# A change to a kernel

A Trainium2 kernel in Tile for eight cores. Each change is traced through the code before it is run; then its result is given, and at the end why.

## The inputs

From the reference program:

~~~python
kernel_name = 'mk_cond_resid_d2_seqx_r4_fb6a28'
~~~

The reference program's inputs, by name, type and shape, before any split over the cores:

~~~text
x: bfloat16 [4, 512, 256]
cond_1024: bfloat16 [4, 256]
L0_cond_w_q: bfloat16 [256, 256]
L0_cond_b_q: bfloat16 [256]
L0_cond_w_k: bfloat16 [256, 256]
L0_cond_b_k: bfloat16 [256]
L0_cond_w_v: bfloat16 [256, 256]
L0_cond_b_v: bfloat16 [256]
L0_cond_w_o: bfloat16 [256, 256]
L0_cond_b_o: bfloat16 [256]
L0_cond_w_f1: bfloat16 [256, 1024]
L0_cond_b_f1: bfloat16 [1024]
L0_cond_w_f2: bfloat16 [1024, 256]
L0_cond_b_f2: bfloat16 [256]
L0_cond_w_ada: bfloat16 [256, 1536]
L0_cond_b_ada: bfloat16 [1536]
L1_cond_Wx: bfloat16 [256, 1024]
L1_cond_Wh: bfloat16 [256, 1024]
L1_cond_b: bfloat16 [1024]
~~~

## The kernel

This version passes the check below. Parts that the changes do not touch are left out, as marked.

~~~python
import math
import concourse.bass as bass
from concourse import mybir
AF = mybir.ActivationFunctionType
ALU = mybir.AluOpType
AX = mybir.AxisListType
F32 = mybir.dt.float32
BF = mybir.dt.bfloat16
N_ITER = 10
LAG = 3
NCH = 4
def _beta(a, b):
    return math.exp(math.lgamma(a) + math.lgamma(b) - math.lgamma(a + b))
RATIO = _beta(8.0, 0.5) / _beta(128.0, 0.5)
EPS = 1e-7
MAXT = 1.0 - 1e-05
CLIP = 0.5 * math.log((1.0 + MAXT) / (1.0 - MAXT))
# ... lines 18 to 20 left out
def kernel(tc, ins, outs):
    nc = tc.nc
    V, A, P, G = nc.vector, nc.scalar, nc.tensor, nc.gpsimd
# ... lines 24 to 27 left out
    es = contextlib.ExitStack()
    es2 = contextlib.ExitStack()
    sb = es.enter_context(tc.sbuf_pool(name="sb", bufs=1))
    def T(shape, dt, name):
        return sb.tile(shape, dt, name=name)
    nc.scalar.preload_act_table_set("natural_log_exp_and_others")
    xb = T([128, 4, 256], BF, "xb")
    x_own = ins["x"][0, bass.ds(par * 256, 256), :].rearrange("(j p) d -> p j d", p=128)
    x_oth = ins["x"][0, bass.ds((1 - par) * 256, 256), :].rearrange("(j p) d -> p j d", p=128)
    condT = T([128, 2], BF, "condT")
    w_ada = T([128, 2, 1536], BF, "w_ada")
    b_ada = T([1, 1536], BF, "b_ada")
    wqkv = T([128, 2, 768], BF, "wqkv")
    bqkv = T([1, 768], BF, "bqkv")
    wo = T([128, 2, 256], BF, "wo")
    bo = T([1, 256], BF, "bo")
    wf1 = T([128, 2, 1024], BF, "wf1")
    bf1 = [T([4, 128], BF, f"bf1{j}") for j in range(2)]
    wf2 = T([128, 8, 256], BF, "wf2")
    bf2 = T([1, 256], BF, "bf2")
# ... lines 48 to 54 left out
    nc.sync.dma_start(out=xb[:, 0:2, :], in_=x_own)
    nc.scalar.dma_start(out=xb[:, 2:4, :], in_=x_oth)
    with nc.allow_non_contiguous_dma(reason="small transposed vector"):
        nc.scalar.dma_start(out=condT[:], in_=ins["cond_1024"].rearrange("o (k p) -> p (o k)", p=128))
    nc.scalar.dma_start(out=b_ada[:], in_=row("L0_cond_b_ada"))
    nc.sync.dma_start(out=w_ada[:, :, 0:512], in_=kview("L0_cond_w_ada")[:, :, 0:512])
    for n, nm in enumerate(["q", "k", "v"]):
        nc.sync.dma_start(out=wqkv[:, :, n * 256:(n + 1) * 256], in_=kview("L0_cond_w_" + nm))
    for n, nm in enumerate(["q", "k", "v"]):
        nc.sync.dma_start(out=bqkv[:, n * 256:(n + 1) * 256], in_=row("L0_cond_b_" + nm))
    nc.sync.dma_start(out=w_ada[:, :, 512:1536], in_=kview("L0_cond_w_ada")[:, :, 512:1536])
    for dst, nm in ((bo, "L0_cond_b_o"), (bf2, "L0_cond_b_f2")):
        nc.sync.dma_start(out=dst[:], in_=row(nm))
    for dst, nm in ((bf1, "L0_cond_b_f1"), (bx, "L1_cond_b")):
        for j in range(2):
            nc.sync.dma_start(out=dst[j][:], in_=ins[nm].rearrange("(b r p) -> b r p", b=2, p=128)[j])
    for dst, nm in ((wo, "L0_cond_w_o"), (wf1, "L0_cond_w_f1"), (wf2, "L0_cond_w_f2"), (wx, "L1_cond_Wx"), (wh, "L1_cond_Wh")):
        nc.sync.dma_start(out=dst[:], in_=kview(nm))
    ident = T([128, 128], BF, "ident")
    ones = T([128, 256], BF, "ones")
    tiny = T([128, 1], F32, "tiny")
    lfloor = T([128, 1], F32, "lfloor")
    V.memset(ones[:], 1.0)
    G.memset(tiny[:], EPS * EPS)
    G.memset(lfloor[:], 2.0 * math.log(EPS))
    G.memset(ident[:], 1.0)
    G.affine_select(out=ident[:], in_=ident[:], pattern=[[1, 128]], base=0, channel_multiplier=-1,
                    compare_op=ALU.is_equal, fill=0.0)
    block = {}
    for w in (128, 64):
        bl = block[w] = T([4, 4 * w], BF, f"block{w}")
        G.memset(bl[:], 1.0)
        G.affine_select(out=bl[:], in_=bl[:], pattern=[[1, 4 * w]], base=0, channel_multiplier=-w, compare_op=ALU.is_ge, fill=0.0)
        G.affine_select(out=bl[:], in_=bl[:], pattern=[[-1, 4 * w]], base=w - 1, channel_multiplier=w, compare_op=ALU.is_ge, fill=0.0)
    pads = [T([128, 16, 32], BF, f"pad{i}") for i in range(6)]
    vaug = [T([128, 16, 17], BF, f"vaug{t}") for t in range(4)]
    for i in (0, 2, 1, 3, 4, 5):
        G.memset(pads[i][:], 0.0)
    for i in range(2, 6):
        G.memset(pads[i][:, :, 16:17], 1.0)
    for t in range(4):
        G.memset(vaug[t][:, :, 16:17], 1.0)
    cnt = [0]
    ET = mybir.EngineType
    def small(n, nm="s"):
        cnt[0] += 1
        return T([128, n], F32, f"{nm}{cnt[0]}")
    def act(o, i, f, **kw):
        return A.activation(o, i, f, **kw)
    def inv_norm(S, n, scale):
        r = small(n, "iv")
        act(r[:], S, AF.Ln, bias=tiny[:], scale=scale)
        act(r[:], r[:], AF.Exp, scale=-0.5)
        return r
    def clip_scale(S, n):
        r = inv_norm(S, n, 1.0 / (CLIP * CLIP))
        V.tensor_scalar(out=r[:], in0=r[:], scalar1=1.0, scalar2=None, op0=ALU.min)
        return r
    junk = T([128, 2048], BF, "junk")
    jk = [0]
    def sumsq(src, dst, w=256):
        o = 256 * (jk[0] % 8)
        jk[0] += 1
        act(junk[:, o:o + w], src, AF.Square, accum_out=dst)
    def log_layernorm_y(Sx, mean, var, n):
        L, nn, l1, l2 = small(n, "L"), small(n, "n"), small(n, "la"), small(n, "lb")
        act(L[:], Sx, AF.Ln, bias=tiny[:])
        yield
        act(nn[:], L[:], AF.Exp, scale=0.5)
        yield
        V.tensor_scalar(out=nn[:], in0=nn[:], scalar1=EPS, scalar2=MAXT, op0=ALU.max, op1=ALU.min)
        yield
        act(l1[:], nn[:], AF.Ln, bias=1.0)
        yield
        act(l2[:], nn[:], AF.Ln, bias=1.0, scale=-1.0)
        yield
        V.tensor_tensor(out=l1[:], in0=l1[:], in1=l2[:], op=ALU.subtract)
        yield
        V.reciprocal(l1[:], l1[:])
        yield
        w, rs = small(n, "w"), small(n, "rs")
        V.scalar_tensor_tensor(out=w[:], in0=l1[:], scalar=4e-6, in1=l1[:], op0=ALU.mult, op1=ALU.mult)
        yield
        V.scalar_tensor_tensor(out=w[:], in0=Sx, scalar=EPS * EPS, in1=w[:], op0=ALU.max, op1=ALU.mult)
        yield
        V.tensor_tensor(out=w[:], in0=w[:], in1=var, op=ALU.add)
        yield
        act(w[:], w[:], AF.Ln)
        yield
        act(rs[:], w[:], AF.Exp, scale=-0.5)
        yield
        return rs
    def run(gen):
        while True:
            try:
                next(gen)
            except StopIteration as e:
                return e.value
    def log_layernorm(*a):
        return run(log_layernorm_y(*a))
    x1f = [T([128, 256], F32, f"x1f{t}") for t in range(2)]
    x1T = [T([128, 2, 128], BF, f"x1T{t}") for t in range(2)]
    Sx = T([128, 4], F32, "Sx")
    adaB = [T([128, 2, 256], BF, f"ada{n}") for n in range(3)]
# ... lines 159 to 262 stand in the diff
        nn, l1, l2, w = small(1, "n"), small(1, "la"), small(1, "lb"), small(1, "w")
        act(nn[:], S, AF.Ln, bias=tiny[:])
        act(nn[:], nn[:], AF.Exp, scale=0.5)
        yield
        V.tensor_scalar(out=nn[:], in0=nn[:], scalar1=EPS, scalar2=MAXT, op0=ALU.max, op1=ALU.min)
        act(l1[:], nn[:], AF.Ln, bias=1.0)
        act(l2[:], nn[:], AF.Ln, bias=1.0, scale=-1.0)
        yield
        V.tensor_tensor(out=l1[:], in0=l1[:], in1=l2[:], op=ALU.subtract)
        yield
        V.reciprocal(l1[:], l1[:])
        yield
        V.scalar_tensor_tensor(out=w[:], in0=l1[:], scalar=4e-6, in1=l1[:], op0=ALU.mult, op1=ALU.mult)
        yield
        V.scalar_tensor_tensor(out=w[:], in0=S, scalar=EPS * EPS, in1=w[:], op0=ALU.max, op1=ALU.mult)
        yield
        return w
    def mobius(t, lin, pre, biasB, gB, xgv, xbase, S_base, dsts, add=None, sumsq_out=None):
        ol, go, xa = [T([128, 256], F32, f"{nm}{cnt[0]}_{t}") for nm in ("ol", "go", "xal")]
        jk2 = T([128, 256], F32, f"jk2_{cnt[0]}_{t}")
        S, xg, om = small(2, "S"), small(1, "xg"), small(1, "om")
        V.scalar_tensor_tensor(out=ol[:], in0=lin, scalar=pre, in1=biasB, op0=ALU.mult, op1=ALU.add)
        sumsq(ol[:], S[:, 0:1])
        yield
        V.tensor_tensor(out=go[:], in0=ol[:], in1=gB, op=ALU.mult)
        sumsq(go[:], S[:, 1:2])
        yield
        V.scalar_tensor_tensor(out=jk2[:], in0=ol[:], scalar=1.0, in1=xgv, op0=ALU.mult, op1=ALU.mult, accum_out=xg[:])
        yield
        L, d, n2, W = small(2, "L"), small(1, "d"), small(1, "n2"), small(1, "W")
        act(L[:], S[:], AF.Ln, bias=tiny[:])
        V.tensor_scalar(out=om[:], in0=S_base, scalar1=-0.5, scalar2=0.5, op0=ALU.mult, op1=ALU.add)
        yield
        V.tensor_scalar(out=d[:], in0=L[:, 0:1], scalar1=-2.0 * math.log(CLIP), scalar2=0.0, op0=ALU.add, op1=ALU.max)
        yield
        V.scalar_tensor_tensor(out=n2[:], in0=L[:, 1:2], scalar=d[:], in1=lfloor[:], op0=ALU.subtract, op1=ALU.max)
        na, e, th, ty, rc = small(1, "na"), small(1, "e"), small(1, "th"), small(1, "ty"), small(1, "rc")
        act(na[:], n2[:], AF.Exp, scale=0.5)
        act(e[:], na[:], AF.Exp, scale=-2.0)
        yield
        V.tensor_tensor(out=d[:], in0=d[:], in1=n2[:], op=ALU.add)
        act(W[:], d[:], AF.Exp, scale=-0.5)
        yield
        V.tensor_scalar(out=rc[:], in0=e[:], scalar1=1.0, scalar2=None, op0=ALU.add)
        V.tensor_scalar(out=th[:], in0=e[:], scalar1=-1.0, scalar2=1.0, op0=ALU.mult, op1=ALU.add)
        yield
        V.reciprocal(rc[:], rc[:])
        A1, y2h, den, q = small(1, "A1"), small(1, "y2h"), small(1, "den"), small(1, "q")
        V.tensor_tensor(out=xg[:], in0=xg[:], in1=W[:], op=ALU.mult)
        yield
        V.tensor_tensor(out=th[:], in0=th[:], in1=rc[:], op=ALU.mult)
        yield
        V.scalar_tensor_tensor(out=y2h[:], in0=th[:], scalar=0.5, in1=th[:], op0=ALU.mult, op1=ALU.mult)
        V.tensor_scalar(out=A1[:], in0=th[:], scalar1=xg[:], scalar2=0.5, op0=ALU.mult, op1=ALU.add)
        V.tensor_tensor(out=q[:], in0=y2h[:], in1=S_base, op=ALU.mult)
        V.scalar_tensor_tensor(out=ty[:], in0=W[:], scalar=th[:], in1=om[:], op0=ALU.mult, op1=ALU.mult)
        yield
        V.tensor_scalar(out=den[:], in0=A1[:], scalar1=q[:], scalar2=0.5 * EPS, op0=ALU.add, op1=ALU.max)
        yield
        V.reciprocal(den[:], den[:])
        V.tensor_tensor(out=A1[:], in0=A1[:], in1=y2h[:], op=ALU.add)
        yield
        al, be = small(1, "al"), small(1, "be")
        V.tensor_tensor(out=al[:], in0=A1[:], in1=den[:], op=ALU.mult)
        V.tensor_tensor(out=be[:], in0=ty[:], in1=den[:], op=ALU.mult)
        if sumsq_out is not None:
            V.tensor_scalar(out=q[:], in0=S_base, scalar1=0.5, scalar2=-0.5, op0=ALU.mult, op1=ALU.add)
            V.tensor_scalar(out=q[:], in0=q[:], scalar1=A1[:], scalar2=0.0, op0=ALU.add, op1=ALU.max)
            V.tensor_tensor(out=sumsq_out, in0=q[:], in1=den[:], op=ALU.mult)
        if add is None:
            act(xa[:], xbase, AF.Identity, scale=al[:])
        else:
            V.scalar_tensor_tensor(out=xa[:], in0=xbase, scalar=al[:], in1=add, op0=ALU.mult, op1=ALU.add)
        for dst in dsts:
# ... lines 337 to 346 stand in the diff
        V.tensor_scalar(out=r[:], in0=r[:], scalar1=1.0, scalar2=None, op0=ALU.min)
        yield
# ... lines 349 to 355 stand in the diff
        act(sqo[:], o[:, :, 0:16], AF.Square)
        V.tensor_tensor(out=ro2[:], in0=ro[:], in1=ro[:], op=ALU.mult)
        yield
        V.tensor_reduce(out=red[:], in_=sqo[:], axis=AX.X, op=ALU.add)
        yield
        V.tensor_tensor(out=ro2[:], in0=red[:], in1=ro2[:], op=ALU.mult)
        r = inv_norm(ro2[:], 16, (RATIO / CLIP) ** 2)
        yield
        V.scalar_tensor_tensor(out=F[:], in0=r[:], scalar=1.0 / RATIO, in1=ro[:], op0=ALU.min, op1=ALU.mult)
        yield
        tb = T([128, 16, 16], BF, f"tb{t}")
        V.tensor_tensor(out=tb[:], in0=o[:, :, 0:16], in1=F[:].unsqueeze(2).to_broadcast([128, 16, 16]), op=ALU.mult)
        tT = T([128, 2, 128], BF, f"tT{t}")
        transposed(pool, tb[:].rearrange("p h d -> p (h d)"), tT)
        yield
        F2, St, jj = small(16, "F2"), small(1, "St"), small(16, "jj")
        V.tensor_tensor(out=F2[:], in0=F[:], in1=F[:], op=ALU.mult)
        V.scalar_tensor_tensor(out=jj[:], in0=F2[:], scalar=1.0, in1=red[:], op0=ALU.mult, op1=ALU.mult, accum_out=St[:])
# ... lines 374 to 383 stand in the diff
        xg1 = T([128, 256], F32, f"xg1{t}")
        G.tensor_tensor(out=xg1[:], in0=xa[:], in1=adaB[2][:, 1, :], op=ALU.mult)
        V.bn_aggr(out=mv2[:], in_=st[:])
        rs2 = small(1, "rs")
        act(rs2[:], w[:], AF.Ln, bias=mv2[:, 1:2])
        act(rs2[:], rs2[:], AF.Exp, scale=-0.5)
        V.scalar_tensor_tensor(out=y[:], in0=xa[:], scalar=mv2[:, 0:1], in1=adaB[2][:, 0, :], op0=ALU.subtract, op1=ALU.mult)
        yield
        Su2, ub = small(1, "Su"), T([128, 256], BF, f"ub{t}")
        V.scalar_tensor_tensor(out=y[:], in0=y[:], scalar=rs2[:], in1=adaB[1][:, 1, :], op0=ALU.mult, op1=ALU.add)
        sumsq(y[:], Su2[:])
        yield
        cs2 = yield from clip_scale_y(Su2[:], 1)
        V.tensor_scalar(out=ub[:], in0=y[:], scalar1=cs2[:], scalar2=None, op0=ALU.mult)
        uT = T([128, 2, 128], BF, f"uT{t}")
        transposed(pool, ub, uT)
        yield
        f1T = [T([128, 4, 128], BF, f"f1T{t}{j}") for j in range(2)]
# ... lines 402 to 432 stand in the diff
        sts, pTs = {}, {}
        NH = 32
        def hd(k):
# ... lines 436 to 453 stand in the diff
                    P.matmul(sts[kk - k][:, kt, :], kT[32 * h:32 * h + 32, g, kt, :], qTa[t][g][32 * h:32 * h + 32, :], start=True, stop=True)
            if nxt is not None:
# ... lines 456 to 471 stand in the diff
                score_max(k + 1)
            nxt = hd(k - 4)[:2] if k >= 4 and k % 4 == 0 and k <= NH else None
            if 6 <= k < NH + 6:
                probs(k - 6, nxt)
            if k >= 8:
                weighted(k - 8)
# ... lines 478 to 483 stand in the diff
                for _ in range(2 if k < NH else 4):
# ... lines 485 to 491 stand in the diff
                P.matmul(acc[c][b].rearrange("p g h n -> p (g h n)"), bx[b][:], block[64][:], start=(b == 0), stop=False,
                         skip_group_check=True)
        def gate_mms(c, w, rhs, ncol):
            for b in range(2):
                for gi in range(2):
                    for hf in range(2):
                        c0 = (2 * b + gi) * 256 + hf * 128
                        for k in range(2):
                            P.matmul(acc[c][b][:, gi, hf, 0:ncol], w[:, k, c0:c0 + 128], rhs(k), start=False, stop=False,
                                     skip_group_check=True)
        def xw(t):
            for c in range(t * NCH // 2, (t + 1) * NCH // 2):
                gate_mms(c, wx, lambda k: x1T[t][:, k, (c * n) % 128:(c * n) % 128 + n], n)
        done = 0
        while posts:
            for p in list(posts):
                try:
                    next(p)
                except StopIteration:
                    posts.remove(p)
                    xw(done)
                    done += 1
    W = n + 1
    ev = T([128, 8, 512], BF, "ev")
    if True:
        HD = [T([128, 257, 2], BF, f"HD{p}") for p in range(2)]
        Hb = [[T([128, n, 2], BF, f"H{p}{c}") for c in range(NCH)] for p in range(2)]
        Hf = T([128, 256, 2], BF, "Hf")
        IF = [T([128, 2, 2, W], BF, f"IF{c}") for c in range(NCH)]
        D1 = [T([128, 2, W], BF, f"D1{c}") for c in range(NCH)]
        C = [T([128, 2, W], F32, f"C{c}") for c in range(NCH)]
        GG = [T([128, 2, n], BF, f"GG{c}") for c in range(NCH)]
        OO = [T([128, n, 2], BF, f"OO{c}") for c in range(NCH)]
        TC = [T([128, n, 2], BF, f"TC{c}") for c in range(NCH)]
        for c in range(NCH):
            G.memset(IF[c][:], 0.0)
            G.memset(D1[c][:], 0.0)
        EV = [T([128, 9, 4], F32, f"EV{k}") for k in range(N_ITER - LAG + 1)]
        SD = [T([128, 4], F32, f"SD{k}") for k in range(N_ITER)]
        G.memset(EV[0][:], 0.0)
        for k in range(N_ITER - LAG + 1):
            if k:
                G.memset(EV[k][:, 8, 2:4], 0.0)
            G.tensor_copy(EV[k][:, 8, 0:2], condT[:])
        gpid = nc.gpsimd.partition_id()
        gpar = gpid % 2
        idx = nc.s_assert_within(nc.gpsimd.snap(8 + gpar * (gpid - 9)), 0, 8)
        def bnd(k, lo):
            return EV[k][:, bass.ds(idx, 1), lo:lo + 2].rearrange("p o c -> p (o c)")
        def hview(c, p, last):
            return Hf[:, c * n:(c + 1) * n, :] if last else Hb[p][c][:]
        NX = N_ITER - LAG
        cc = es2.enter_context(tc.collective(replica_groups=[list(range(8))], shared_outs=[EV[k + 1][:, 0:8, :] for k in range(NX)] + [ev[:]],
                                             sems=NX + 1))
        with tc.manual_schedule(engines={ET.Pool}):
            G.tensor_copy(HD[0][:, 0, :], bnd(0, 0))
            G.tensor_copy(D1[0][:, :, 0], bnd(0, 2))
            incs = {}
            NS = N_ITER * NCH
            cur = 0
            for s in range(N_ITER * NCH + 2):
                it, c = divmod(s, NCH)
                live = it < N_ITER
                pit, pcn = divmod(s - 1, NCH)
                if live:
                    if it == 0:
                        if c == 0:
                            gate_mms(c, wh, lambda k: HD[0][:, 0:1, k], 1)
                    else:
                        gate_mms(c, wh, lambda k: HD[it % 2][:, c * n:(c + 1) * n, k], n)
                    if c:
                        G.tensor_copy(D1[c][:, :, 0], C[c - 1][:, :, W - 1])
                    act(IF[c][:, :, :, 1:W], acc[c][0], AF.Sigmoid)
                    act(GG[c][:], acc[c][1][:, 1], AF.Tanh)
                if 1 <= s <= NS:
                    act(TC[pcn][:].rearrange("p n h -> p h n"), C[pcn][:, :, 1:W], AF.Tanh)
                if live:
                    act(OO[c][:].rearrange("p n h -> p h n"), acc[c][1][:, 0], AF.Sigmoid)
                    V.tensor_tensor(out=D1[c][:, :, 1:W], in0=IF[c][:, 0, :, 1:W], in1=GG[c][:], op=ALU.mult)
                if s >= 2:
                    qit, qc = divmod(s - 2, NCH)
                    if qit < N_ITER - 1:
                        hd = HD[(qit + 1) % 2][:, qc * n + 1:(qc + 1) * n + 1, :]
                        hv = hview(qc, qit % 2, False)
                        if qit == 0:
                            V.tensor_copy(hd, hv)
                        else:
                            V.tensor_tensor(out=hd, in0=hv, in1=hview(qc, 1 - qit % 2, False), op=ALU.subtract)
                if live:
                    V.tensor_tensor_scan(C[c][:].rearrange("p a b -> p (a b)"), IF[c][:, 1].rearrange("p a b -> p (a b)"),
                                         D1[c][:].rearrange("p a b -> p (a b)"), initial=0.0, op0=ALU.mult, op1=ALU.add)
                if 1 <= s <= NS:
                    V.tensor_tensor(out=hview(pcn, pit % 2, pit == N_ITER - 1), in0=OO[pcn][:], in1=TC[pcn][:], op=ALU.mult)
                if live and c == 1 and 1 <= it <= NX:
                    j = it - 1
                    G.tensor_copy(SD[j][:, 0:2], Hb[j % 2][NCH - 1][:, n - 1, :])
                    G.tensor_copy(SD[j][:, 2:4], C[NCH - 1][:, :, W - 1])
                    incs[j] = cc.remote_dma_broadcast_einops(EV[it][:, 0:8, :], SD[j][:], remote_sem=cc.sems[j], repeat="R p f -> S p R f")
                if live and c == 2 and it + 1 < N_ITER:
                    src = max(it + 2 - LAG, 0)
                    hb = HD[(it + 1) % 2][:, 0, :]
                    if src != cur:
                        cc.wait_inc(cc.sems[src - 1], incs[src - 1], acquire=[EV[src][:, 0:8, :]])
                        G.tensor_tensor(out=hb, in0=bnd(src, 0), in1=bnd(cur, 0), op=ALU.subtract)
                        G.tensor_copy(D1[0][:, :, 0], bnd(src, 2))
                        cur = src
                    else:
                        G.memset(hb, 0.0)
# ... lines 600 to 609 stand in the diff
        nc.sync.dma_start(out=out.rearrange("b (h j p) d -> p (b h) j d", h=2, p=128),
                          in_=ev[:].rearrange("p r (j d) -> p r j d", j=2))
    es.close()
~~~

## The check

Each version is built for the chip and then run in the instruction-level simulator with its race detector on. The run must end, and the outputs must be finite and agree with the reference within bounds. A version can fail by a data race, a semaphore race, a deadlock, NaN or inf, wrong values, a read of memory that it has not written, or a refusal by the build. The simulator fills memory that was never written with NaN and refuses most reads of bytes that still belong to an earlier tile. Tile gives a tile its slot at its first write; tiles of one tag take their slots in the order in which the code first writes them, while other ready work may be reordered; a deadlock over slots is found when the kernel is built. The race detector takes semaphore waits and drains, with what follows from them, as order. Queue order serves between TensorE's matmuls and transposes, except in the row-tile case below; on another engine it does not order a compute instruction's write after an earlier compute instruction's read, whatever the distance. It also counts as data races, when nothing orders them, two engines on one PSUM bank and 32-partition quadrant, reads included; two matmuls from different row tiles of one tiling mode into one bank and quadrant; and two Pool instructions in which different Q7 cores both read or both write the same 16 partitions, the cores being counted from each operand's start partition. A wait on an engine's compute instruction covers its earlier compute instructions. Most reads of SBUF or PSUM bytes last written under another tensor's name are refused, padding included.

## Change 1, to the kernel above

~~~diff
--- before.py
+++ after.py
@@ -159,104 +159,129 @@
     condB = T([128, 2, 128], BF, "condB")
     boB, bf2B = T([128, 256], BF, "boB"), T([128, 256], BF, "bf2B")
     xg0 = [T([128, 256], F32, f"xg0{t}") for t in range(2)]
-    with tc.psum_pool(name="pa", bufs=1) as pa:
-        def ada(n):
-            ps = pa.tile([128, 2, 256], F32, name="ada_ps", tag="qk", bufs=4)
-            pf = ps[:].rearrange("p a b -> p (a b)")
-            for k in range(2):
-                P.matmul(pf, condB[:, k, :], w_ada[:, k, n * 512:(n + 1) * 512], start=(k == 0), stop=False)
-            P.matmul(pf, ones[0:1, 0:128], b_ada[0:1, n * 512:(n + 1) * 512], start=False, stop=True)
+    pb = es.enter_context(tc.psum_pool(name="pb", bufs=1))
+    def bank(tag, bufs, name):
+        return pb.tile([128, 512], F32, name=name, tag=tag, bufs=bufs)
+    def bank_s(name):
+        return bank("s", 3, name)
+    def bank_st(name):
+        return bank("st", 3, name)
+    def tp(name):
+        return pb.tile([128, 4, 128], BF, name=name, tag="tp", bufs=2)
+    def ada(n):
+        ps = bank_st("ada_ps")
+        for k in range(2):
+            P.matmul(ps[:], condB[:, k, :], w_ada[:, k, n * 512:(n + 1) * 512], start=(k == 0), stop=False)
+        P.matmul(ps[:], ones[0:1, 0:128], b_ada[0:1, n * 512:(n + 1) * 512], start=False, stop=True)
+        for j in range(2):
+            src = ps[:, 256 * j:256 * j + 256]
+            A.add(adaB[n][:, j, :], src, 1.0) if (n, j) in ((0, 1), (2, 0)) else A.copy(adaB[n][:, j, :], src)
+    mv = T([128, 4, 2], F32, "mv0")
+    V.tensor_copy(condB[:], condT[:].unsqueeze(2).to_broadcast([128, 2, 128]))
+    for t in range(4):
+        sumsq(xb[:, t, :], Sx[:, t:t + 1])
+    for t in range(4):
+        st = small(6, "bn")
+        V.bn_stats(out=st[:], in_=xb[:, t, :])
+        V.bn_aggr(out=mv[:, t, :], in_=st[:])
+    rs = log_layernorm(Sx[:], mv[:, :, 0], mv[:, :, 1], 4)
+    ada(0)
+    u = [T([128, 256], BF, f"u{t}") for t in range(4)]
+    xm = [T([128, 256], BF, f"xm{t}") for t in range(4)]
+    xmT = [T([128, 2, 128], BF, f"xmT{t}") for t in range(4)]
+    kT = T([128, 4, 4, 128], BF, "kT")
+    qT = T([128, 2, 4, 128], BF, "qT")
+    Su = [small(2, "Su") for _ in range(2)]
+    for t in range(4):
+        V.scalar_tensor_tensor(out=u[t][:], in0=xb[:, t, :], scalar=mv[:, t, 0:1], in1=adaB[0][:, 1, :],
+                               op0=ALU.subtract, op1=ALU.mult)
+    for t in range(4):
+        V.scalar_tensor_tensor(out=u[t][:], in0=u[t][:], scalar=rs[:, t:t + 1], in1=adaB[0][:, 0, :],
+                               op0=ALU.mult, op1=ALU.add)
+        sumsq(u[t][:], Su[t // 2][:, t % 2:t % 2 + 1])
+        if t % 2:
+            cs = clip_scale(Su[t // 2][:], 2)
+            for j in (t - 1, t):
+                V.tensor_scalar(out=xm[j][:], in0=u[j][:], scalar1=cs[:, j % 2:j % 2 + 1], scalar2=None, op0=ALU.mult)
+    def proj(dst, t, lo, hi):
+        P.matmul(dst, ones[0:1, 0:128], bqkv[0:1, lo:hi], start=True, stop=False)
+        for k in range(2):
+            P.matmul(dst, xmT[t][:, k, :], wqkv[:, k, lo:hi], start=False, stop=(k == 1))
+    pq = [bank_s("qk0_ps"), bank_s("k12_ps"), bank_s("k3_ps")]
+    for t in range(4):
+        pt = tp("xT_ps")
+        for k in range(2):
+            P.transpose(pt[:, k, :], xm[t][:, k * 128:(k + 1) * 128], ident[:])
+        A.copy(xmT[t][:], pt[:, 0:2, :])
+        if t == 0:
+            proj(pq[0][:], 0, 0, 512)
+        else:
+            proj(pq[(t + 1) // 2][:, 256 * ((t + 1) % 2):256 * ((t + 1) % 2) + 256], t, 256, 512)
+    def head_sums(srcs, squares=None):
+        N = sum(w for _, w in srcs) // 16
+        g = N // 16
+        sh = small(N + g, "sh")
+        o = 0
+        for src, w in srcs:
+            sq = sb.tile([128, 512], F32, name="sq", tag="sq", bufs=3)
+            act(sq[:, 0:w], src, AF.Square)
+            V.tensor_reduce(out=sh[:, o:o + w // 16], in_=sq[:, 0:w].rearrange("p (h d) -> p h d", d=16), axis=AX.X, op=ALU.add)
+            o += w // 16
+        V.tensor_reduce(out=sh[:, N:N + g], in_=sh[:, 0:N].rearrange("p (g h) -> p g h", h=16), axis=AX.X, op=ALU.add)
+        return sh, N, g
+    def head_factors(sh, N, g):
+        r = inv_norm(sh[:], N + g, 1.0 / (CLIP * CLIP))
+        V.tensor_scalar(out=r[:, N:N + g], in0=r[:, N:N + g], scalar1=1.0, scalar2=RATIO, op0=ALU.min, op1=ALU.mult)
+        fh = small(N, "fh")
+        V.tensor_tensor(out=fh[:].rearrange("p (g h) -> p g h", h=16), in0=r[:, 0:N].rearrange("p (g h) -> p g h", h=16),
+                        in1=r[:, N:N + g].unsqueeze(2).to_broadcast([128, g, 16]), op=ALU.min)
+        return fh
+    def scaled(dst, src, f, E=V):
+        E.tensor_tensor(out=dst, in0=src.rearrange("p (h d) -> p h d", d=16), in1=f.unsqueeze(2).to_broadcast([128, 16, 16]), op=ALU.mult)
+    def pad_T(pad, dst, copy):
+        pt = tp("qT_ps")
+        for g in range(4):
+            P.transpose(pt[:, g, :], pad[:, g * 4:(g + 1) * 4, :].rearrange("p h d -> p (h d)"), ident[:])
+        copy(dst, pt[:])
+    f = head_factors(*head_sums([(pq[0][:], 512), (pq[1][:], 512), (pq[2][:, 0:256], 256)]))
+    for i, (pad, src, dst) in enumerate(((pads[0], pq[0][:, 0:256], qT[:, 0]), (pads[2], pq[0][:, 256:512], kT[:, :, 0, :]),
+                                         (pads[3], pq[1][:, 0:256], kT[:, :, 1, :]), (pads[4], pq[1][:, 256:512], kT[:, :, 2, :]),
+                                         (pads[5], pq[2][:, 0:256], kT[:, :, 3, :]))):
+        scaled(pad[:, :, 0:16], src, f[:, 16 * i:16 * i + 16])
+        pad_T(pad, dst, A.copy if i < 4 else V.tensor_copy)
+    ada(1)
+    ada(2)
+    ps = bank_st("bias_ps")
+    for j, (brow, dst) in enumerate(((bo, boB), (bf2, bf2B))):
+        P.matmul(ps[:, 256 * j:256 * j + 256], ones[0:1, 0:128], brow[:], start=True, stop=True)
+        A.copy(dst[:], ps[:, 256 * j:256 * j + 256])
+    for t in range(2):
+        G.tensor_tensor(out=xg0[t][:], in0=xb[:, t, :], in1=adaB[1][:, 0, :], op=ALU.mult)
+    def side_work():
+        parts = []
+        for pr in range(2):
+            vp = bank_st("v_ps")
             for j in range(2):
-                A.add(adaB[n][:, j, :], ps[:, j, :], 1.0) if (n, j) in ((0, 1), (2, 0)) else A.copy(adaB[n][:, j, :], ps[:, j, :])
-        mv = T([128, 4, 2], F32, "mv0")
-        V.tensor_copy(condB[:], condT[:].unsqueeze(2).to_broadcast([128, 2, 128]))
-        for t in range(4):
-            sumsq(xb[:, t, :], Sx[:, t:t + 1])
-        for t in range(4):
-            st = small(6, "bn")
-            V.bn_stats(out=st[:], in_=xb[:, t, :])
-            V.bn_aggr(out=mv[:, t, :], in_=st[:])
-        rs = log_layernorm(Sx[:], mv[:, :, 0], mv[:, :, 1], 4)
-        ada(0)
-        u = [T([128, 256], BF, f"u{t}") for t in range(4)]
-        xm = [T([128, 256], BF, f"xm{t}") for t in range(4)]
-        xmT = [T([128, 2, 128], BF, f"xmT{t}") for t in range(4)]
-        kT = T([128, 4, 4, 128], BF, "kT")
-        qT = T([128, 2, 4, 128], BF, "qT")
-        Su = [small(2, "Su") for _ in range(2)]
-        for t in range(4):
-            V.scalar_tensor_tensor(out=u[t][:], in0=xb[:, t, :], scalar=mv[:, t, 0:1], in1=adaB[0][:, 1, :],
-                                   op0=ALU.subtract, op1=ALU.mult)
-        for t in range(4):
-            V.scalar_tensor_tensor(out=u[t][:], in0=u[t][:], scalar=rs[:, t:t + 1], in1=adaB[0][:, 0, :],
-                                   op0=ALU.mult, op1=ALU.add)
-            sumsq(u[t][:], Su[t // 2][:, t % 2:t % 2 + 1])
-            if t % 2:
-                cs = clip_scale(Su[t // 2][:], 2)
-                for j in (t - 1, t):
-                    V.tensor_scalar(out=xm[j][:], in0=u[j][:], scalar1=cs[:, j % 2:j % 2 + 1], scalar2=None, op0=ALU.mult)
-        qks = []
-        for t in range(4):
-            lo = 0 if t < 2 else 256
-            qk = pa.tile([128, 512], F32, name="qk_ps", tag="qk", bufs=4)
-            qks.append(qk)
-            P.matmul(qk[:, lo:512], ones[0:1, 0:128], bqkv[0:1, lo:512], start=True, stop=False)
-            pt = pa.tile([128, 2, 128], BF, name="xT_ps", tag="tp", bufs=2)
-            for k in range(2):
-                P.transpose(pt[:, k, :], xm[t][:, k * 128:(k + 1) * 128], ident[:])
-            A.copy(xmT[t][:], pt[:])
-            for k in range(2):
-                P.matmul(qk[:, lo:512], xmT[t][:, k, :], wqkv[:, k, lo:512], start=False, stop=(k == 1))
-        def head_factors(srcs, w, name):
-            nh = w // 16
-            N = nh * len(srcs)
-            g = N // 16
-            sh = small(N + g, "sh")
-            for j, src in enumerate(srcs):
-                sq = sb.tile([128, 512], F32, name="sq", tag="sq", bufs=3)
-                act(sq[:, 0:w], src, AF.Square)
-                V.tensor_reduce(out=sh[:, j * nh:(j + 1) * nh], in_=sq[:, 0:w].rearrange("p (h d) -> p h d", d=16), axis=AX.X, op=ALU.add)
-            V.tensor_reduce(out=sh[:, N:N + g], in_=sh[:, 0:N].rearrange("p (g h) -> p g h", h=16), axis=AX.X, op=ALU.add)
-            r = inv_norm(sh[:], N + g, 1.0 / (CLIP * CLIP))
-            V.tensor_scalar(out=r[:, N:N + g], in0=r[:, N:N + g], scalar1=1.0, scalar2=RATIO, op0=ALU.min, op1=ALU.mult)
-            fh = small(N, "fh")
-            V.tensor_tensor(out=fh[:].rearrange("p (g h) -> p g h", h=16), in0=r[:, 0:N].rearrange("p (g h) -> p g h", h=16),
-                            in1=r[:, N:N + g].unsqueeze(2).to_broadcast([128, g, 16]), op=ALU.min)
-            return fh
-        def scaled(dst, src, f):
-            V.tensor_tensor(out=dst, in0=src.rearrange("p (h d) -> p h d", d=16), in1=f.unsqueeze(2).to_broadcast([128, 16, 16]), op=ALU.mult)
-        def pad_T(pad, dst):
-            pt = pa.tile([128, 4, 128], BF, name="qT_ps", tag="tp", bufs=2)
-            for g in range(4):
-                P.transpose(pt[:, g, :], pad[:, g * 4:(g + 1) * 4, :].rearrange("p h d -> p (h d)"), ident[:])
-            A.copy(dst, pt[:])
-        for t in range(2):
-            f = head_factors([qks[t][:]], 512, "qk")
-            scaled(pads[t][:, :, 0:16], qks[t][:, 0:256], f[:, 0:16])
-            scaled(pads[2 + t][:, :, 0:16], qks[t][:, 256:512], f[:, 16:32])
-            pad_T(pads[t], qT[:, t])
-            pad_T(pads[2 + t], kT[:, :, t, :])
-        f = head_factors([qks[2][:, 256:512], qks[3][:, 256:512]], 256, "k")
-        for t in (2, 3):
-            scaled(pads[2 + t][:, :, 0:16], qks[t][:, 256:512], f[:, (t - 2) * 16:(t - 1) * 16])
-            pad_T(pads[2 + t], kT[:, :, t, :])
+                proj(vp[:, 256 * j:256 * j + 256], 2 * pr + j, 512, 768)
+            vs = T([128, 512], F32, f"vs{pr}")
+            A.copy(vs[:], vp[:])
+            parts.append((vs, head_sums([(vp[:], 512)])))
+            yield
         for pr in range(2):
-            vp = pa.tile([128, 2, 256], F32, name="v_ps", tag="v", bufs=2)
+            vs, hs = parts[pr]
+            fv = head_factors(*hs)
             for j in range(2):
-                P.matmul(vp[:, j, :], ones[0:1, 0:128], bqkv[0:1, 512:768], start=True, stop=False)
-                for k in range(2):
-                    P.matmul(vp[:, j, :], xmT[2 * pr + j][:, k, :], wqkv[:, k, 512:768], start=False, stop=(k == 1))
-            fv = head_factors([vp[:].rearrange("p a b -> p (a b)")], 512, "v")
-            for j in range(2):
-                scaled(vaug[2 * pr + j][:, :, 0:16], vp[:, j, :], fv[:, 16 * j:16 * j + 16])
-        ada(1)
-        ada(2)
-        ps = pa.tile([128, 2, 256], F32, name="ada_ps", tag="qk", bufs=4)
-        for j, (brow, dst) in enumerate(((bo, boB), (bf2, bf2B))):
-            P.matmul(ps[:, j, :], ones[0:1, 0:128], brow[:], start=True, stop=True)
-            A.copy(dst[:], ps[:, j, :])
-        for t in range(2):
-            G.tensor_tensor(out=xg0[t][:], in0=xb[:, t, :], in1=adaB[1][:, 0, :], op=ALU.mult)
+                scaled(vaug[2 * pr + j][:, :, 0:16], vs[:, 256 * j:256 * j + 256], fv[:, 16 * j:16 * j + 16], G)
+            yield
+        q1 = bank_st("q1_ps")
+        proj(q1[:, 0:256], 1, 0, 256)
+        hs = head_sums([(q1[:, 0:256], 256)])
+        yield
+        fq = head_factors(*hs)
+        scaled(pads[1][:, :, 0:16], q1[:, 0:256], fq[:])
+        yield
+        pad_T(pads[1], qT[:, 1], A.copy)
+        yield
     qTa = [[T([128, 128], BF, f"qTa{t}{g}") for g in range(4)] for t in range(2)]
     osb = [T([128, 16, 17], F32, "osb0")]
     def logmap_layernorm_y(S):
@@ -337,10 +362,10 @@
             V.scalar_tensor_tensor(out=dst, in0=go[:], scalar=be[:], in1=xa[:], op0=ALU.mult, op1=ALU.add)
         yield
     def transposed(pool, src, dst, eng=None):
-        pt = pool.tile([128, 2, 128], BF, name="t_ps", tag="tp", bufs=1)
+        pt = tp("t_ps")
         for k in range(2):
             P.transpose(pt[:, k, :], src[:, k * 128:(k + 1) * 128], ident[:])
-        (eng or A.copy)(dst[:], pt[:])
+        (eng or A.copy)(dst[:], pt[:, 0:2, :])
     def clip_scale_y(S, n):
         r = inv_norm(S, n, 1.0 / (CLIP * CLIP))
         yield
@@ -349,7 +374,8 @@
         return r
     def post(t, pool, mtag, nb, o):
         def mt(shape, nm):
-            return pool.tile(shape, F32, name=nm, tag=mtag, bufs=nb)
+            b = bank_st(nm)
+            return b[:].rearrange("p (a b) -> p a b", a=4) if len(shape) == 3 else b[:, 0:shape[1]]
         ro, ro2, red, F = small(16, "ro"), small(16, "ro2"), small(16, "red"), small(16, "F")
         sqo = T([128, 16, 16], F32, f"sqo{t}")
         V.reciprocal(ro[:], o[:, :, 16])
@@ -374,10 +400,10 @@
         cst = yield from clip_scale_y(St[:], 1)
         ol = mt([128, 256], "ol_ps")
         for k in range(2):
-            P.matmul(ol[:], tT[:, k, :], wo[:, k, :], start=(k == 0), stop=(k == 1))
+            P.matmul(ol, tT[:, k, :], wo[:, k, :], start=(k == 0), stop=(k == 1))
         xa = T([128, 256], F32, f"xa{t}")
         Sa = small(1, "Sa")
-        yield from mobius(t, ol[:], cst[:], boB[:], adaB[1][:, 0, :], xg0[t][:], xb[:, t, :], Sx[:, t:t + 1], [xa[:]], sumsq_out=Sa[:])
+        yield from mobius(t, ol, cst[:], boB[:], adaB[1][:, 0, :], xg0[t][:], xb[:, t, :], Sx[:, t:t + 1], [xa[:]], sumsq_out=Sa[:])
         st, mv2, y = small(6, "bn"), small(2, "mv"), T([128, 256], F32, f"y{t}")
         w = yield from logmap_layernorm_y(Sa[:])
         V.bn_stats(out=st[:], in_=xa[:])
@@ -402,31 +428,30 @@
         sqf = [T([128, 4, 128], BF, f"sqf{t}{j}") for j in range(2)]
         for j in range(2):
             fp = mt([128, 4, 128], "f1_ps")
-            P.matmul(fp[:].rearrange("p a b -> p (a b)"), bf1[j][:], block[128][:], start=True, stop=False, skip_group_check=True)
+            P.matmul(fp.rearrange("p a b -> p (a b)"), bf1[j][:], block[128][:], start=True, stop=False, skip_group_check=True)
             for c in range(4):
                 c0 = (4 * j + c) * 128
                 for k in range(2):
                     P.matmul(fp[:, c, :], wf1[:, k, c0:c0 + 128], uT[:, k, :], start=False, stop=(k == 1), skip_group_check=True)
             if j == 0:
-                V.tensor_copy(f1T[j][:], fp[:])
+                V.tensor_copy(f1T[j][:], fp)
             else:
-                A.copy(f1T[j][:], fp[:])
+                A.copy(f1T[j][:], fp)
             yield
         f2 = mt([128, 256], "f2_ps")
         for j in range(2):
             V.tensor_tensor(out=sqf[j][:], in0=f1T[j][:], in1=f1T[j][:], op=ALU.mult)
             for c in range(4 * j, 4 * j + 4):
-                P.matmul(f2[:], f1T[j][:, c % 4, :], wf2[:, c, :], start=(c == 0), stop=(c == 7))
+                P.matmul(f2, f1T[j][:, c % 4, :], wf2[:, c, :], start=(c == 0), stop=(c == 7))
             yield
-        nrm = pool.tile([128, 1], F32, name="nrm_ps", tag="tp", bufs=1)
+        nrm = tp("nrm_ps").bitcast(F32)[:, 0, 0:1]
         for c in range(8):
-            P.matmul(nrm[:], sqf[c // 4][:, c % 4, :], ones[:, 0:1], start=(c == 0), stop=(c == 7))
-        cf = yield from clip_scale_y(nrm[:], 1)
+            P.matmul(nrm, sqf[c // 4][:, c % 4, :], ones[:, 0:1], start=(c == 0), stop=(c == 7))
+        cf = yield from clip_scale_y(nrm, 1)
         x1b = T([128, 256], BF, f"x1b{t}")
-        yield from mobius(t, f2[:], cf[:], bf2B[:], adaB[2][:, 1, :], xg1[:], xa[:], Sa[:], [x1b[:], x1f[t][:]], add=xb[:, t, :])
+        yield from mobius(t, f2, cf[:], bf2B[:], adaB[2][:, 1, :], xg1[:], xa[:], Sa[:], [x1b[:], x1f[t][:]], add=xb[:, t, :])
         transposed(pool, x1b, x1T[t], V.tensor_copy)
         yield
-    pb = es.enter_context(tc.psum_pool(name="pb", bufs=1))
     es2.enter_context(tc.manual_schedule(engines={ET.PE, ET.Activation, ET.DVE}))
     if True:
         ops = [None, None]
@@ -436,18 +461,18 @@
             return k // 16, (k % 16) // 4, k % 4
         def score_max(k):
             t, g, h = hd(k)
-            s = pb.tile([128, 512], F32, name="s_ps", tag="s", bufs=3)
+            s = bank_s("s_ps")
             P.matmul(s[:], qT[32 * h:32 * h + 32, t, g, :], kT[32 * h:32 * h + 32, g, :, :].rearrange("p a b -> p (a b)"),
                      start=True, stop=True)
             V.tensor_reduce(out=pads[t][:, 4 * g + h, 16:17], in_=s[:], axis=AX.X, op=ALU.max, negate=True)
         def aug(t, g):
-            pt = pb.tile([128, 128], BF, name="qTa_ps", tag="tp", bufs=1)
-            P.transpose(pt[:], pads[t][:, g * 4:(g + 1) * 4, :].rearrange("p h d -> p (h d)"), ident[:])
-            A.copy(qTa[t][g][:], pt[:])
+            pt = tp("qTa_ps")
+            P.transpose(pt[:, 0, :], pads[t][:, g * 4:(g + 1) * 4, :].rearrange("p h d -> p (h d)"), ident[:])
+            A.copy(qTa[t][g][:], pt[:, 0, :])
         def probs(k, nxt):
             sts = []
             for kk in (k, k + 1):
-                sts.append(pb.tile([128, 4, 128], F32, name="st_ps", tag="st", bufs=3))
+                sts.append(bank_st("st_ps")[:].rearrange("p (a b) -> p a b", a=4))
             for kt in range(4):
                 for kk in (k, k + 1):
                     t, g, h = hd(kk)
@@ -456,16 +481,17 @@
                 aug(*nxt)
             for kk in (k, k + 1):
                 pTs[kk] = sb.tile([128, 4, 128], BF, name="pT", tag="pT", bufs=5)
-                act(pTs[kk][:], sts[kk - k][:], AF.Exp, scale=0.25)
+                act(pTs[kk][:], sts[kk - k], AF.Exp, scale=0.25)
         def weighted(k):
             t, g, h = hd(k)
             if k % 16 == 0:
-                ops[t] = pb.tile([128, 512], F32, name="o_ps", tag="o", bufs=1)[:, 0:272].rearrange("p (h d) -> p h d", d=17)
+                ops[t] = bank("o", 1, "o_ps")[:, 0:272].rearrange("p (h d) -> p h d", d=17)
             for kt in range(4):
                 P.matmul(ops[t][:, k % 16, :], pTs[k][:, kt, :], vaug[kt][:, k % 16, :], start=(kt == 0), stop=(kt == 3))
             if k == 15:
                 A.copy(osb[t][:], ops[t])
         posts = []
+        side = side_work()
         for k in range(0, NH + 8, 2):
             if k < NH:
                 score_max(k)
@@ -478,6 +504,7 @@
                 weighted(k - 7)
             if k == 4:
                 aug(*nxt)
+            next(side, None)
             if k == 24:
                 posts.append(post(0, pb, "st", 3, osb[0][:]))
             if posts:
@@ -485,7 +512,7 @@
                     next(posts[0])
         posts.append(post(1, pb, "st", 3, ops[1]))
         n = 256 // NCH
-        accb = [pb.tile([128, 512], F32, name=f"acc{c}", tag="s" if c < 3 else "o", bufs=3 if c < 3 else 1) for c in range(NCH)]
+        accb = [bank_s(f"acc{c}") if c < 3 else bank("o", 1, f"acc{c}") for c in range(NCH)]
         acc = [[accb[c][:, 256 * b:256 * b + 256].rearrange("p (g h n) -> p g h n", g=2, h=2) for b in range(2)] for c in range(NCH)]
         for c in range(NCH):
             for b in range(2):
@@ -600,10 +627,10 @@
     if True:
         ob = T([128, 2, 256], BF, "ob")
         for c in range(2):
-            pt = pb.tile([128, 2, 128], BF, name="h_ps", tag="tp", bufs=1)
+            pt = tp("h_ps")
             for hf in range(2):
                 P.transpose(pt[:, hf, :], Hf[:, c * 128:(c + 1) * 128, hf], ident[:])
-            V.tensor_tensor(out=ob[:, c, :], in0=pt[:].rearrange("p a b -> p (a b)"), in1=x1f[c][:], op=ALU.add)
+            V.tensor_tensor(out=ob[:, c, :], in0=pt[:, 0:2, :].rearrange("p a b -> p (a b)"), in1=x1f[c][:], op=ALU.add)
         inc = cc.remote_dma_broadcast_einops(ev[:], ob[:].rearrange("p a b -> p (a b)"), remote_sem=cc.sems[NX], repeat="R p f -> S p R f")
         cc.wait_inc(cc.sems[NX], inc, acquire=[ev[:]])
         es2.close()
~~~

### Trace

1. The hunks in order.
 - Setup: pool `pa` is dropped and `pb` opens early. The helpers are `bank_s` (tag "s", 3 bufs), `bank_st` (tag "st", 3 bufs), `tp` (tag "tp", 2 bufs, [128,4,128] BF) and `bank("o", 1, ...)`. The q, k and bias work is rewritten, and the v and second-q work becomes the generator `side_work`.
 - `transposed`: takes `tp("t_ps")` and copies `pt[:, 0:2, :]`.
 - `post`: `mt` returns views of `bank_st`; `ol`, `fp` and `f2` lose their `[:]`; `nrm` is a bitcast view of a `tp` tile; the late opening of `pb` goes.
 - `score_max`, `aug`, `probs`, `weighted`: these use the new helpers.
 - Main loop: `next(side, None)` once per trip.
 - `accb`: three "s" banks and the "o" bank.
 - Tail: `h_ps` comes from `tp`.

2. Order of the early tiles. Do the projections overrun "s"? `pq` holds three tiles of tag "s": qk0, k12, k3. For t=0 the write is `pq[0][:]`; t=1 gives index 1, columns 0 to 255; t=2 gives index 1, columns 256 to 511; t=3 gives index 2, columns 0 to 255. The reads are `pq[0][:]`, `pq[1][:]`, `pq[2][:, 0:256]`, so every column read was written. In bank 1 the second group starts after the first is finished, and the Trainium skill's PSUM page says `first_mm` clears bits and not data, so the columns for t=1 stay.

3. Factor indices. `head_sums` on widths 512, 512, 256 gives N=80 and g=5, with `sh` 85 wide; columns 0 to 79 and 80 to 84 are all filled. `f[:, 16*i:16*i+16]` for i=0..4 ends at 80. Heads 0 to 15 belong to q0 and 16 to 31 to k0, matching the pad order 0, 2, 3, 4, 5. It closes on those numbers.

4. `side_work` against its consumers. The trips are k=0, 2, 4, ... Trip k=0 makes v for pr=0 and k=2 for pr=1; trip k=4 scales vaug[0] and vaug[1], and k=6 scales vaug[2] and vaug[3]. The first `weighted(0)` is written in trip 8, so `vaug[kt]` is complete in program order. Trip 8 projects q1, trip 10 scales pads[1], trip 12 transposes it into `qT[:, 1]`. The first read of t=1 is `score_max(16)` in trip 16. Column 16 of pads[1] is zero from the memset when trip 12 transposes it, and the max enters there later. Nothing is read early.

5. Is the Pool operand legal? `scaled(..., G)` reads `vs[...]`, an SBUF copy made by `A.copy(vs[:], vp[:])`, not PSUM, so the rule that GpSimd cannot touch PSUM is kept. `fv` and `vaug` are SBUF as well.

6. The nrm view. `tp("nrm_ps").bitcast(F32)` turns [128,4,128] BF into [128,4,64] F32; `[:, 0, 0:1]` is 4 bytes at offset 0 of the tile, aligned for an fp32 matmul output. The eight matmuls write that column and `clip_scale_y` reads it. Consistent.

7. Slots of "st" in the loop. Tiles come as ada0, ada1, ada2, bias, then v, v, then pairs from `probs` with q1 and the first `post` tile between, and finally the other `post` tiles. Each is freed by a copy, a square or an Exp. From k=6, `probs` writes two tiles, and the Exps free them before the next trip's pair. For q1, written in trip 8 after `probs(2)`, one slot of three remains beside the pair. No cycle shows in the printed lines.

8. PSUM space of the single pool. Does everything fit at once? Before the change there were two pools, one after the other: `pa` with "qk" 4, "tp" 2, "v" 2, which is 8 banks, and `pb` with "s" 3, "st" 3, "tp" 1, "o" 1, also 8. After it, `pb` has:
 - "s": 3 tiles of 512 F32, 3 × 2048 = 6144 bytes.
 - "st": 3 × 2048 = 6144 bytes.
 - "o": 1 × 2048 = 2048 bytes.
 - "tp": 2 tiles of 4 × 128 BF, each 1024 bytes of data.

9. The decisive figure is what a "tp" slot takes. If slots were packed at 1024 bytes, the sum would be 14336 + 2048 = 16384, exactly the 16 KiB of a partition. But the pool pads every PSUM tile to whole banks, and two live tiles never share a bank. Each "tp" slot therefore takes 2048 bytes, and the sum is 14336 + 4096 = 18432 bytes, nine banks. The Trainium skill's PSUM page gives 8 banks of 2 KiB per partition. The overrun is one bank.

10. Could tags share a bank because their uses are apart in time? The slots of a tag belong to the pool for as long as it is open: `pb` is entered on `es` and closes with `es.close()` at the end. All four tags are live together in the loop anyway: `score_max` on "s", `probs` on "st", `weighted` on "o", `aug` and `transposed` on "tp". The second "tp" slot thus has no bank to go to. The old `pb` used `bufs=1` for "tp", which is how it filled exactly eight.

11. Remaining places. `accb` takes three "s" slots and "o" after the scores and `osb`/`ops` uses, as before. `h_ps` reads `pt[:, 0:2, :]`, both halves written by the two transposes. The views without `[:]` in `post` keep their shapes: `ol` and `f2` are [128, 256], `fp` is [128,4,128].

12. Weighing: indices, first writes and engines close in steps 2 to 7. The bank total does not: nine padded banks against eight, on every schedule and before anything runs. If the allocator did pack two "tp" tiles into one bank, PE writes to one beside ACT reads of the other would be the next concern, but one-bank padding excludes that. The forecast is a refusal by the build for lack of PSUM space.

Verdict before the run: the build refuses it (chance of passing: 10 in 100).

### Result

The version was refused by the build.

~~~text
ValueError: Not enough space for pool "pb" with 18 kb per partition, max_allocated=0 in MemoryType.PSUM. There was 8 banks left
Pool allocated at kernel.py:200
~~~

## Trying a fix

Steps 8 to 10 found this fault. The message's 18 kb is their 18432 bytes for pool "pb", nine padded banks, against its "8 banks left". One bank must go: "s" needs three for `pq`, "st" three for `q1` beside a pair, so the second "tp" slot goes.

~~~diff
--- before.py
+++ after.py
@@ -168,5 +168,5 @@
         return bank("st", 3, name)
     def tp(name):
-        return pb.tile([128, 4, 128], BF, name=name, tag="tp", bufs=2)
+        return pb.tile([128, 4, 128], BF, name=name, tag="tp", bufs=1)
     def ada(n):
         ps = bank_st("ada_ps")
~~~

The sum becomes 3 + 3 + 1 + 1 = 8 banks, 16384 bytes. Each printed "tp" tile is filled and read out before the next one is first written, `nrm_ps` included, since `inv_norm` reads it before the first yield. One slot therefore brings no circular wait. What remains is a hidden fault in the new order of `side_work` or in the values, which the refused build never reached. Chance of passing: 84 in 100.

The patched version passed the check.

The pass confirms that with one "tp" slot pool "pb" fits, and that no deadlock, race or wrong value lay behind the refusal. It cures the fault for the check; it was not run on a chip. The patch gives up the second "tp" slot, so a transpose into one bank can no longer overlap the copy out of another. Whether "s" or "st" could pass with two slots was not run.

## Why change 1 failed

The padding of every PSUM tile to whole banks decides the case, together with the eight banks per partition that the Trainium skill's PSUM page gives. Before the change, `pa` gave its banks back when its `with` block ended, before the later `pb` was opened, so its two "tp" slots never counted beside "s", "st" and "o".

On a chip. The build refuses this version, so no program exists and nothing reaches a chip.

The trace in hindsight. Steps 8 to 10 decided it. The message settles the doubt in step 9 over packing two 1024-byte tiles into one bank, and the patched version, with one slot fewer, passed. The counts in step 3, the generator's trips in step 4 and the old pools' banks in step 8 hold on recount. One sentence of step 7 is false on the printed code: not every "st" tile is freed by a copy, a square or an Exp. The last read of `q1` is the Vector multiply `scaled(pads[1][:, :, 0:16], q1[:, 0:256], fq[:])`, written in trip 10 after that trip's pair from `probs`, and `ol` and `f2` are read by the `scalar_tensor_tensor` that opens `mobius`. This has no bearing on the refusal. Step 7's "No cycle shows" rested on the printed lines; the patched version, which keeps the three "st" slots, ran without a deadlock.

To carry over. For the PSUM pools that are open at one time, with no tile placed by `offset=`, add up bufs over all their tags in whole banks, counting a half-bank tile as one; the sum may not exceed eight. Count again when a change merges pools that were open in turn into one that stays open.
